# A change to a kernel

A Trainium2 kernel in raw Bass. Each change is traced through the code before it is run; then its result is given, and at the end why.

## The inputs

From the reference program:

~~~python
kernel_name = 'mk_decoder_preln_d4_seqx_r8_1fc3be'
~~~

The reference program's inputs, by name, type and shape:

~~~text
x: float32 [4, 256, 256]
ctx_1024: float32 [4, 256, 128]
fside_BxS2xS2_0: float32 [4, 256, 256]
fside_BxSx2_0: float32 [4, 256, 2]
L0_attn_norm_w: float32 [256]
L0_attn_in_proj_w: float32 [6448, 256]
L0_attn_conv_w: float32 [3072, 4]
L0_attn_conv_b: float32 [3072]
L0_attn_dt_bias: float32 [48]
L0_attn_A_log: float32 [48]
L0_attn_D_param: float32 [48]
L0_attn_inner_norm_w: float32 [3072]
L0_attn_out_proj_w: float32 [256, 3072]
L0_attn_conv_state: float32 [1, 3072, 3]
L0_attn_ssm_state: float32 [1, 48, 128, 64]
L0_xattn_Wq: float32 [128, 128]
L0_xattn_bq: float32 [128]
L0_xattn_Wk: float32 [128, 128]
L0_xattn_bk: float32 [128]
L0_ffn_gate_w: float32 [256, 64]
L0_ffn_gate_proj: float32 [64, 256, 96]
L0_ffn_up_proj: float32 [64, 256, 96]
L0_ffn_down_proj: float32 [64, 96, 256]
L1_attn_Wq: float32 [256, 256]
L1_attn_bq: float32 [256]
L1_attn_Wk: float32 [256, 256]
L1_attn_bk: float32 [256]
L1_attn_Wv: float32 [256, 256]
L1_attn_bv: float32 [256]
L1_attn_Wo: float32 [256, 256]
L1_attn_bo: float32 [256]
L1_xattn_in_proj_w: float32 [256, 128]
L1_xattn_conv_w: float32 [256, 4]
L1_xattn_conv_b: float32 [256]
L1_xattn_x_proj_w: float32 [40, 256]
L1_xattn_dt_proj_w: float32 [256, 8]
L1_xattn_dt_proj_b: float32 [256]
L1_xattn_A_log: float32 [256, 16]
L1_xattn_D: float32 [256]
L1_ffn_weight: float32 [256, 256]
L1_ffn_bias: float32 [256]
L2_attn_Wq: float32 [256, 256]
L2_attn_Wk: float32 [64, 256]
L2_attn_Wv: float32 [64, 256]
L2_attn_Wo: float32 [256, 256]
L2_ffn_w_r: float32 [256]
L2_ffn_b_r: float32 []
L2_ffn_w1: float32 [256, 1024]
L2_ffn_b1: float32 [1024]
L2_ffn_w2: float32 [1024, 256]
L2_ffn_b2: float32 [256]
L3_attn_W_in: float32 [8224, 256]
L3_attn_W_out: float32 [256, 2048]
L3_attn_gamma: float32 [2048]
L3_attn_beta: float32 [2048]
L3_attn_D: float32 [32, 64]
L3_xattn_Wq: float32 [256, 256]
L3_xattn_Wkv: float32 [128, 512]
L3_xattn_Wout: float32 [256, 256]
L3_xattn_bout: float32 [256]
L3_ffn_wg: float32 [256, 8]
L3_ffn_w1: float32 [8, 128, 256]
L3_ffn_w2: float32 [8, 256, 128]
~~~

## The kernel

This version passes the check below. Parts that the changes do not touch are left out, as marked.

~~~python
from contextlib import ExitStack
import numpy as np
import concourse.bass as bass
from concourse import mybir
F32 = mybir.dt.float32
BF16 = mybir.dt.bfloat16
ALU = mybir.AluOpType
ACT = mybir.ActivationFunctionType
AX = mybir.AxisListType.X
P = 128
B = 4
S = 256
# ... lines 13 to 27 left out
class Stage:
# ... lines 29 to 32 left out
    def sem(self, *names):
        new = [self.nc.alloc_semaphore(f"{self.name}_{n}", num=SEM_BASE + len(self.sems) + i)
               for i, n in enumerate(names)]
        self.sems += new
        return new if len(new) > 1 else new[0]
    def sbuf(self, name, shape, dtype=F32):
        return self.stack.enter_context(self.nc.sbuf_tensor(f"{self.name}_{name}", shape, dtype))
# ... lines 40 to 52 left out
    def link(instruction):
        count[0] += 1
        instruction.then_inc(sem, 1)
        engine.wait_ge(sem, count[0])
        return instruction
# ... lines 58 to 63 left out
def normalize(nc, g, loads=(), rms=False, early=None, ones_in=()):
    if not rms:
        return normalize_by_halves(nc, g, loads, early, ones_in)
    res, xn, xT = g["res"], g["xn"], g["xT"]
    with Stage(nc, f"ln{g['stage']}") as st:
# ... lines 69 to 75 left out
        v_chain, var_ready, a_chain, rstd_ready, xn_ready, transposed, copied, added = st.sem(
# ... lines 77 to 80 left out
        with st.block() as block:
# ... lines 82 to 130 left out
            def _(act):
                nc.scalar.preload_act_table_set(EXP_LN)
                for turn in range(1, 2 + rms):
                    for to in ones_in[:1] if turn == 1 else ones_in[1:]:
                        n, groups = to.shape[0], to.shape[1]
# ... lines 136 to 139 left out
                    nc.scalar.activation(rstd[:, :], logv[:, :], ACT.Exp, scale=-0.5).then_inc(rstd_ready, 1)
# ... lines 141 to 145 left out
            def _(pool):
                if rms:
                    for t in range(NT):
                        pool.wait_ge(xn_ready, t + 1)
                        nc.gpsimd.tensor_tensor(res[:, t, :], res[:, t, :], xn[:, t, :], ALU.add).then_inc(added, 1)
# ... lines 151 to 159 left out
def normalize_by_halves(nc, g, loads, early, ones_in):
    res, xn, xT = g["res"], g["xn"], g["xT"]
    H = NT // 2
    with Stage(nc, f"ln{g['stage']}") as st:
# ... lines 164 to 171 left out
        stats_done, moments, root, half_root, refine, rstd, shifted, xn_v, xn_a, transposed, w_in, var_ready, log_done = st.sem(
            "stats_done", "moments", "root", "half_root", "refine", "rstd", "shifted", "xn_v", "xn_a", "transposed",
            "w_in", "var_ready", "log_done")
        with st.block() as block:
# ... lines 176 to 184 left out
            def _(dve):
                def stat(t):
                    nc.vector.bn_stats(stats[:, t, :], res[:, t, :]).then_inc(stats_done, 1)
# ... lines 188 to 192 left out
                def guess(h):
# ... lines 194 to 255 left out
            def _(act):
                nc.scalar.preload_act_table_set(EXP_LN)
                for h in range(2):
                    at = slice(h * H, (h + 1) * H)
                    act.wait_ge(var_ready, h + 1)
                    nc.scalar.activation(logv[:, at], var[:, at], ACT.Ln).then_inc(log_done, 1)
                    act.wait_ge(log_done, h + 1)
                    nc.scalar.activation(y[:, 0, at], logv[:, at], ACT.Exp, scale=-0.5).then_inc(root, 1)
                for h in range(2):
                    act.wait_ge(rstd, h + 1)
                    act.wait_ge(shifted, h + 1)
                    for t in (h * H + 2, h * H + 3):
                        nc.scalar.activation(xn[:, t, :], res[:, t, :], ACT.Identity, bias=shift[:, t:t + 1],
                                             scale=y[:, 1, t:t + 1]).then_inc(xn_a, 1)
                act.wait_ge(transposed, 2)
                nc.scalar.copy(xT[:, :, 1, :], pt[:, 1, :, 0:S])
                act.wait_ge(transposed, B)
                nc.scalar.copy(xT[:, 1, B - 1, :], pt[:, B - 1, 1, 0:S])
            @block.tensor
            def _(pe):
                for b in range(B):
# ... lines 277 to 280 left out
                    for k in range(KT):
                        for t in range(ST):
                            last = nc.tensor.transpose(pt[:, b, k, t * P:(t + 1) * P],
                                                       xn[:, ST * b + t, k * P:(k + 1) * P], g["ident"][:, :])
# ... lines 285 to 287 left out
HQ = 16
# ... lines 289 to 291 left out
def mamba2(nc, g):
    I = g["in"]
    with Stage(nc, "l0w") as wst:
# ... lines 295 to 298 left out
        heads = wst.sbuf("heads", [L0_H, 2])
        pick = wst.sbuf("pick", [102, P], BF16)
        rowsL = wst.sbuf("rowsL", [102, 2, L0_HQ, S], BF16)
        rowsR = wst.sbuf("rowsR", [102, 2, L0_HQ, S], BF16)
        normalize(nc, g, [(heads[:, :], I["l0_heads"]), (w_in[:, :, :], I["l0_w_in"]), (chan[:, :, :], I["l0_chan"]),
                          (pick[:, :], I["l0_pick"])],
# ... lines 305 to 311 stand in the diff
    U = B * L0_J
    FIRST, END = -4, U + 8
    NROWS = 6
# ... lines 315 to 341 left out
    with Stage(nc, "l0") as st:
# ... lines 343 to 347 left out
        dec = st.sbuf("dec", [P, 2, 2, SC])
        ec = st.sbuf("ec", [P, 2, S])
        gg = st.sbuf("gg", [P, 2, SC])
# ... lines 351 to 355 left out
        m3 = st.sbuf("m3", [P, 2, SC])
# ... lines 357 to 362 left out
        dt, bT, hc = xn[0:L0_H, 0:6, :], xn[:, 6, :], xn[:, 7, :]
# ... lines 364 to 366 left out
        pd = st.psum("pd", [P, 2, 512])
        ph = st.psum("ph", [P, 512])
        py = st.psum("py", [P, 512])
        po = st.psum("po", [P, 512])
        (h0_in, w_out_in, rows, pool_chain, neg_exp, neg_done) = st.sem(
            "h0_in", "w_out_in", "rows", "pool_chain", "neg_exp", "neg_done")
        (x_proj, ident_done, edge_done, tap_done, th_done, xf_done, pt_written, pt_read, pd_done, ph_done,
         dec_done, ec_done, gg_done, hc_done, xd_done, py_done, y_done, sq_done, sum_done, z_done, thz_done,
         sz_done, yg_done, out_done, sg_done) = st.sem(
            "x_proj", "ident_done", "edge_done", "tap_done", "th_done", "xf_done", "pt_written", "pt_read", "pd_done",
            "ph_done", "dec_done", "ec_done", "gg_done", "hc_done", "xd_done", "py_done", "y_done", "sq_done",
            "sum_done", "z_done", "thz_done", "sz_done", "yg_done", "out_done", "sg_done")
        (dt_act, dt_dve, split_done, ms_done, log_done, guess, v_chain, res_done) = st.sem(
            "dt_act", "dt_dve", "split_done", "ms_done", "log_done", "guess", "v_chain", "res_done")
        EDGE = 7
        with st.block() as block:
            @block.sync
            def _(sp):
                sp.dma_start(h0[:, :], I["l0_h0"]).then_inc(h0_in, 16)
                for b in range(B):
                    sp.wait_ge(split_done, b + 1)
                    if b >= 2:
                        sp.wait_ge(ph_done, (b - 1) * L0_J)
                    for i in range(3):
                        sp.dma_start(rowsR[i:i + 97:32, b % 2, :, :], cs[:, i, :]).then_inc(rows, 16)
                        sp.dma_start(rowsL[i + 3:i + 100:32, b % 2, :, :], cs[:, 3 + i, :]).then_inc(rows, 16)
# ... lines 393 to 398 left out
            def _(pe):
# ... lines 400 to 402 left out
                def project(out, c0, w, b):
                    for k in range(KT):
                        last = nc.tensor.matmul(out, w_in[:, k, c0:c0 + w], xT[:, k, b, :],
                                                start=(k == 0), stop=(k == KT - 1))
                    return last
                for n in range(FIRST, END):
# ... lines 409 to 413 left out
                    if has(u):
# ... lines 415 to 417 left out
                        for t in range(ST):
                            last = nc.tensor.transpose(pt[:, t * P:(t + 1) * P], xf[:, u % RX, t * P:(t + 1) * P],
                                                       ident[:, :])
                        last.then_inc(pt_written, 1)
                        if j == 0:
                            pe.wait_ge(rows, 16 * NROWS * (b + 1))
                        if u >= 1:
                            pe.wait_ge(dec_done, u)
                            pe.wait_ge(ec_done, u)
                            pe.wait_ge(hc_done, u)
                        heads2 = (2 * j, 2 * j + 1)
                        left, right = rowsL[:, b % 2, :, :], rowsR[:, b % 2, :, :]
# ... lines 430 to 445 stand in the diff
                                         start=True, stop=True).then_inc(ph_done, 1)
                    u = n - 3
                    if has(u):
                        b, j = divmod(u, L0_J)
                        pe.wait_ge(gg_done, u + 1)
                        if u >= 1:
                            pe.wait_ge(y_done, u)
                        for e in range(2):
                            half = slice(e * L0_HD, (e + 1) * L0_HD)
                            nc.tensor.matmul(py[half, 0:S], xtok[:, u % 2, 0, half], gg[:, e, 0:S],
                                             start=True, stop=False)
                        for e in range(2):
                            half = slice(e * L0_HD, (e + 1) * L0_HD)
                            last = nc.tensor.matmul(py[half, P:S], xtok[:, u % 2, 1, half], gg[:, e, S:SC],
# ... lines 460 to 465 left out
                    if has(u):
# ... lines 467 to 470 left out
                        if j == 0 and b >= 1:
                            pe.wait_ge(res_done, ST * b)
# ... lines 473 to 501 left out
            def _(act):
                nc.scalar.activation(neg_a[:, :], heads[:, 1:2], ACT.Exp).then_inc(neg_exp, 1)
                for n in range(FIRST, END):
# ... lines 505 to 510 left out
                    if has(n):
# ... lines 512 to 516 left out
                        nc.scalar.activation(acc[:, n % RA, :], px[:, 0:S], ACT.Identity,
                                             bias=chan[:, n % L0_J, 4:5], scale=chan[:, n % L0_J, 3:4]
# ... lines 519 to 526 left out
                    if has(u):
# ... lines 528 to 530 left out
                        nc.scalar.copy(xtok[:, u % 2, :, :], pt[:, 0:S].rearrange("p (t c) -> p t c", t=ST)
                                       ).then_inc(pt_read, 1)
                        act.wait_ge(pd_done, u + 1)
                        if u >= 2:
                            act.wait_ge(gg_done, u - 1)
                            act.wait_ge(hc_done, u - 1)
                        nc.scalar.activation(dec[:, u % 2, :, :], pd[:, :, 0:SC], ACT.Exp).then_inc(dec_done, 1)
                        act.wait_ge(ph_done, u + 1)
                        nc.scalar.activation(ec[:, u % 2, :], ph[:, 0:S], ACT.Exp).then_inc(ec_done, 1)
                    u = n - 4
                    if has(u):
                        b, j = divmod(u, L0_J)
                        act.wait_ge(y_done, u + 1)
                        if j == 0:
                            if b >= 2:
                                act.wait_ge(res_done, ST * (b - 1))
# ... lines 547 to 555 left out
                    if has(u):
# ... lines 557 to 559 left out
                        nc.scalar.activation(thz[:, u % 2, :], pz[:, 0:S], ACT.Tanh, scale=0.5).then_inc(thz_done, 1)
# ... lines 561 to 564 left out
                    if b is not None:
                        if 3 in ks:
                            if b >= 1:
                                act.wait_ge(split_done, b)
                            nc.scalar.activation(dt[:, 0, :], pt[0:L0_H, S:2 * S], ACT.Identity,
                                                 bias=heads[:, 0:1]).then_inc(pt_read, 1)
                        if 4 in ks:
                            act.wait_ge(pt_read, pt_at["element", n - 1] + 1)
                            nc.scalar.activation(dt[:, 1, :], dt[:, 0, :], ACT.Abs).then_inc(dt_act, 1)
                        if 5 in ks:
                            act.wait_ge(dt_act, 3 * b + 1)
                            nc.scalar.activation(dt[:, 2, :], dt[:, 1, :], ACT.Exp, scale=-1.0).then_inc(dt_act, 1)
# ... lines 577 to 582 left out
                        if 12 in ks:
                            if b >= 2:
                                act.wait_ge(gg_done, (b - 1) * L0_J)
                            nc.scalar.copy(m3[:, b % 2, 0:S], pt[:, S:2 * S]).then_inc(pt_read, 1)
                        if 14 in ks:
                            nc.scalar.copy(m3[:, b % 2, S:SC], pt[:, S:S + P]).then_inc(pt_read, 1)
                    if bn is not None and kn == 4:
                        nc.scalar.copy(small[:, 0, :], pt[:, S:S + ST]).then_inc(pt_read, 1)
                    if (b is not None and 6 in ks) or (bn is not None and kn == 6):
                        nc.scalar.preload_act_table_set(EXP_LN)
                        if b is not None:
                            act.wait_ge(dt_act, 3 * b + 2)
                            nc.scalar.activation(dt[:, 3, :], dt[:, 2, :], ACT.Ln, bias=1.0).then_inc(dt_act, 1)
                        if bn is not None:
                            act.wait_ge(ms_done, bn + 1)
                            nc.scalar.activation(small[:, 2, :], small[:, 1, :], ACT.Ln).then_inc(log_done, 1)
                            act.wait_ge(log_done, bn + 1)
                            nc.scalar.activation(small[:, 3, :], small[:, 2, :], ACT.Exp,
                                                 scale=-0.5).then_inc(guess, 1)
# ... lines 602 to 638 left out
            def _(dve):
                link = in_order(dve, v_chain)
                dt_steps = [0]
                def dt_link(instruction):
                    dt_steps[0] += 1
                    instruction.then_inc(dt_dve, 1)
# ... lines 645 to 650 left out
                for n in range(FIRST, END):
                    b, k = norm_step(n)
                    if b is not None and k == 7:
                        dve.wait_ge(guess, b + 1)
                        newton_rsqrt(nc, link, small[:, 3, :], small[:, 1, :], small[:, 4, :])
                        dve.wait_ge(out_done, (b + 1) * L0_J)
                        for t in range(ST):
                            nc.vector.scalar_tensor_tensor(
                                out=res4(res)[:, b, t, :], in0=po[:, t * D:(t + 1) * D], scalar=small[:, 3, t:t + 1],
                                in1=res4(res)[:, b, t, :], op0=ALU.mult, op1=ALU.add).then_inc(res_done, 1)
                    v = n - 3
                    if has(v):
                        bv, jv = divmod(v, L0_J)
                        dve.wait_ge(ec_done, v + 1)
                        if v >= 1:
                            dve.wait_ge(xd_done, v)
# ... lines 667 to 677 stand in the diff
                    w = n - 4
                    if has(w):
                        dve.wait_ge(thz_done, w + 1)
# ... lines 681 to 711 left out
                    if b is not None and k == 5:
                        dve.wait_ge(pt_read, pt_at["element", n - 1] + 1)
                        nc.vector.tensor_scalar(small[:, 1, :], small[:, 0, :], 1.0 / L0_I, LN_EPS, ALU.mult,
                                                ALU.add).then_inc(ms_done, 1)
                    b, ks = dt_step(n)
                    for k in ks:
                        if k == 8:
                            dve.wait_ge(dt_act, 3 * b + 3)
# ... lines 720 to 723 left out
                        else:
                            dve.wait_ge(dt_dve, dt_steps[0])
# ... lines 726 to 745 left out
                        if k == 17:
                            nc.vector.tensor_scalar(cs[:, 5, :], cs[:, 2, :], -1.0, None,
                                                    ALU.mult).then_inc(split_done, 1)
def res4(res):
    return res[:, :, :].rearrange("p (b t) d -> p b t d", b=B)
def warm_up(nc, out, identb, maskT, n=WARM_UP):
    for _ in range(n):
        nc.tensor.matmul(out, identb[:, :], maskT[:, :], start=True, stop=True)
# ... lines 754 to 760 left out
    nc.vector.tensor_scalar(parts[4], parts[1], -1.0, None, ALU.mult)
    nc.vector.tensor_scalar(parts[5], parts[2], -1.0, None, ALU.mult).then_inc(done, 1)
# ... lines 763 to 779 stand in the diff
    with Stage(nc, "l0xw") as wst:
        w = wst.sbuf("w", [CTX, 2, CTX])
        bias = wst.sbuf("bias", [CTX, 2])
        normalize(nc, g, [(w[:, :, :], I["l0x_w"]), (bias[:, :], I["l0x_b"]), (g["ctxT"][:, :, :], I["ctxT"])])
        with Stage(nc, "l0x") as st:
# ... lines 785 to 792 left out
            proj, qk_done, energy, max_done, att_done, v_chain, scaled, transp, attT_done, mixed, added = st.sem(
                "proj", "qk_done", "energy", "max_done", "att_done", "v_chain", "scaled", "transp", "attT_done",
                "mixed", "added")
            with st.block() as block:
                @block.tensor
                def _(pe):
                    for b in range(B + 1):
# ... lines 800 to 813 left out
                        if b >= 1:
# ... lines 815 to 818 left out
                            for m in range(KT):
                                for n in range(KT):
                                    last = nc.tensor.transpose(pT[:, i % 2, n, m * P:(m + 1) * P],
                                                               att[:, i % 2, m, n * P:(n + 1) * P], g["ident"][:, :])
# ... lines 823 to 856 left out
                def _(dve):
                    link = in_order(dve, v_chain)
                    for b in range(B + 1):
# ... lines 860 to 868 left out
                        if b >= 1:
                            dve.wait_ge(mixed, b)
                            now = res4(res)[:, b - 1, :, :]
                            nc.vector.tensor_tensor(now, now, po[:, (b - 1) % 2, :, :], ALU.add).then_inc(added, 1)
MOE_E, MOE_F, MOE_N, MOE_RING = 64, 96, 48, 6
MOE_BIG = 2.0 ** 63
def mixture(nc, g):
    res, xT, I = g["res"], g["xT"], g["in"]
    TOK = B * S
    with Stage(nc, "moe") as wst:
# ... lines 879 to 886 left out
        with Stage(nc, "moee") as st:
# ... lines 888 to 924 left out
            logits, v_chain, shifted, prob_done, xb_done, zeroed = st.sem(
                "logits", "v_chain", "shifted", "prob_done", "xb_done", "zeroed")
            (cast, g_done, u_done, g_read, u_read, exp_done, one_plus, ln_done, inv_done, gated, h_done,
             o_done, o_act, o_dve, used, summed, rounded) = st.sem(
                "cast", "g_done", "u_done", "g_read", "u_read", "exp_done", "one_plus", "ln_done",
                "inv_done", "gated", "h_done", "o_done", "o_act", "o_dve", "used", "summed", "rounded")
            with st.block() as block:
# ... lines 932 to 939 left out
                def _(pool):
# ... lines 941 to 952 left out
                    for i in range(U):
                        pool.wait_ge(exp_done, i + 1)
# ... lines 955 to 994 left out
                def _(act):
                    for k in range(KT):
                        nc.scalar.copy(xb[:, k, :], xT[:, k, :, :].rearrange("p b s -> p (b s)")).then_inc(xb_done, 1)
                    act.wait_ge(shifted, 1)
                    nc.scalar.activation(prob[:, :, :], rest[:, :, :], ACT.Exp).then_inc(prob_done, 1)
                    for i in range(U + LAG):
                        if i < U:
# ... lines 1002 to 1007 left out
                            nc.scalar.activation(ex[:, i % 4, :], gb[:, i % 4, :], ACT.Exp,
                                                 scale=-1.0).then_inc(exp_done, 1)
# ... lines 1010 to 1017 left out
                        if 1 <= i <= U:
# ... lines 1019 to 1024 left out
                            nc.scalar.activation(ex[:, j % 4, :], lx[:, j % 2, :], ACT.Exp,
                                                 scale=-1.0).then_inc(inv_done, 1)
# ... lines 1027 to 1117 left out
def project_heads(nc, g, name, items, v, stacks, qparts, kparts, HD, carried, tables_of=()):
# ... lines 1119 to 1122 left out
    heads, hd = vaug.shape[2], vaug.shape[3] - 1
    with Stage(nc, name) as st:
# ... lines 1125 to 1132 left out
        proj, taken, qf_done, split_done, v_chain, v_proj, v_done = st.sem(
# ... lines 1134 to 1138 left out
        with st.block() as block:
# ... lines 1140 to 1164 left out
            def _(act):
                slots = [(stack, n) for n in range(stacks[0].shape[1]) for stack in stacks]
                for u in steps:
# ... lines 1168 to 1185 left out
                    if u < len(slots):
                        stack, n = slots[u]
                        flat = stack[:, n, :, :].rearrange("p h t -> p (h t)").bitcast(F32)
                        nc.scalar.activation(flat, g["ones"][:, 0:1].broadcast_to([P, flat.shape[1]]), ACT.Copy,
                                             scale=0.0).then_inc(cleared, 1)
# ... lines 1191 to 1201 left out
            def _(dve):
# ... lines 1203 to 1216 left out
                def rotate(u):
                    (w, ws, bias, tables, src, out), half = units[u]
                    width = w.shape[2]
                    now = qf[0:width, u % 2, :]
# ... lines 1221 to 1229 left out
                def split(u):
                    (w, ws, bias, tables, src, out), half = units[u]
                    width = w.shape[2]
                    now = qf[0:width, u % 2, :]
# ... lines 1234 to 1275 left out
def attend(nc, g, name, H, HD, NKV, causal, scale, qparts, kparts, stacks, vaug, w_out, b_out, carried):
    res, ident, identb = g["res"], g["ident"], g["identb"]
# ... lines 1278 to 1288 left out
    with Stage(nc, name) as st:
# ... lines 1290 to 1320 left out
        with st.block() as block:
# ... lines 1322 to 1373 left out
                            last = nc.tensor.matmul(pS[:, at % 2, k, q0:q0 + P], identb[:, :], g["maskT"][:, :],
                                                    start=False, stop=True)
# ... lines 1376 to 1437 left out
            def _(act):
                for i in STEPS:
                    at = i - LAG
                    if 0 <= at < N:
# ... lines 1442 to 1444 left out
                        if causal:
                            nc.scalar.activation(ex[:, at % XR, 0, :], pS[:, at % 2, 0, :], ACT.Exp, scale=scale)
                            nc.scalar.activation(ex[:, at % XR, 1, P:S], pS[:, at % 2, 1, P:S], ACT.Exp,
                                                 scale=scale).then_inc(exp_done, 1)
# ... lines 1449 to 1534 left out
    I, xT = g["in"], g["xT"]
# ... lines 1536 to 1552 left out
    I, xT = g["in"], g["xT"]
# ... lines 1554 to 1573 left out
    I, xT = g["in"], g["xT"]
# ... lines 1575 to 1610 left out
        link(nc.vector.scalar_tensor_tensor(out=out, in0=turns[:, :], scalar=-PI_A, in1=ang[:, :],
                                            op0=ALU.mult, op1=ALU.add))
# ... lines 1613 to 1621 left out
    res, xn, I = g["res"], g["xn"], g["in"]
# ... lines 1623 to 1631 left out
            exp_done = st.sem("exp_done")
# ... lines 1633 to 1855 left out
                            last = nc.tensor.matmul(py[:, n, :], g["ident"][:, :], hc[:, i % R, q, :],
                                                    start=(c == 0 and n == 0 and q == 0),
                                                    stop=(c == NCH - 1 and n == M1_ET - 1 and q == CH - 1))
# ... lines 1859 to 1862 left out
def ternary(nc, g):
    res, xT, I = g["res"], g["xT"], g["in"]
    with Stage(nc, "l1fw") as wst:
# ... lines 1866 to 1868 left out
        with Stage(nc, "l1f") as st:
# ... lines 1870 to 1875 left out
            v_chain, q_done, turned, qT_done, outp, added, summed = st.sem(
# ... lines 1877 to 1919 left out
def half_tokens(nc, g, ahead):
    res, xT, I = g["res"], g["xT"], g["in"]
    with Stage(nc, "l2fw") as wst:
# ... lines 1923 to 1928 left out
        before = wst.sbuf("before", [P, ST, S])
        normalize(nc, g, [(w_r[:, :, :], I["l2f_wr"]), (b_r[:, :], I["l2f_br"]), (before[:, :, :], I["before"]),
                          (w1[:, :, :], I["l2f_w1"]), (b1[:, :], I["l2f_b1"])])
        with Stage(nc, "l2f") as st:
# ... lines 1933 to 1966 left out
            with st.block() as block:
# ... lines 1968 to 1995 left out
                            nc.tensor.transpose(po[0:NT, 0, 0:P], score[:, :], g["ident"][:, :]).then_inc(turned, 1)
# ... lines 1997 to 2014 left out
                def _(act):
# ... lines 2016 to 2020 left out
                    for n in range(2):
                        act.wait_ge(angle, n + 1)
                        nc.scalar.activation(rope[:, n, :], rope[:, n, :], ACT.Sin,
                                             scale=1.0 if n == 0 else meta[:, 1:2]).then_inc(sine, 1)
                @block.vector
                def _(dve):
# ... lines 2027 to 2033 left out
                    for t in range(NT):
                        now = row[:, (t // ST) * S:(t // ST + 1) * S]
# ... lines 2036 to 2057 left out
def top_experts(nc, g):
    res, xT, I = g["res"], g["xT"], g["in"]
# ... lines 2060 to 2160 left out
def quant_experts(nc, g):
    res, xT, I, ctxT = g["res"], g["xT"], g["in"], g["ctxT"]
    ident, identb, ones = g["ident"], g["identb"], g["ones"]
    LAST = 2 * B - 1
    with Stage(nc, "l2xw") as wst:
        wgu = wst.sbuf("wgu", [P, KT, B, S])
        normalize(nc, g, [(wgu[:, :, :, :], I["l2x_gu"])])
        with Stage(nc, "l2x") as st:
# ... lines 2169 to 2209 left out
            with st.block() as block:
# ... lines 2211 to 2296 left out
                def _(act):
                    def root(n, m):
                        act.wait_ge(ratio, n + 1)
                        nc.scalar.activation(m[1], m[0], ACT.Ln).then_inc(log_done, 1)
                        act.wait_ge(log_done, n + 1)
                        nc.scalar.activation(m[2], m[1], ACT.Exp, scale=0.5).then_inc(guess, 1)
                    def scale(u, n):
                        for k in range(kts(u)):
                            last = nc.scalar.activation(sc[:, u, n, k, :], source(u, n, k), ACT.Copy,
                                                        scale=factor(u, n, k))
# ... lines 2307 to 2318 left out
                    def sigmoid(u):
                        act.wait_ge(h_done, u + 1)
                        nc.scalar.activation(sig[:, u, :, :], h[:, u, :, 0:EXP_I], ACT.Exp,
                                             scale=-1.0).then_inc(exp_done, 1)
                        act.wait_ge(exp_done, u + 1)
# ... lines 2324 to 2326 left out
                        nc.scalar.activation(sig[:, u, :, :], sig[:, u, :, :], ACT.Exp,
                                             scale=-1.0).then_inc(sig_done, 1)
# ... lines 2329 to 2498 left out
L3_G = L3_H // HQ
def half_tokens_then_mamba3(nc, g):
    with Stage(nc, "l3w") as wst:
# ... lines 2502 to 2510 left out
        rowsL = wst.sbuf("rowsL", [38, HQ, S], BF16)
        rowsR = wst.sbuf("rowsR", [38, HQ, S], BF16)
        g["stage"] = 9
        normalize(nc, g, early=(w_in_in, 16), ones_in=(rowsL, rowsR))
# ... lines 2515 to 2521 stand in the diff
            mamba3_ends(nc, g, "l3c", m, b, b + 1)
        mamba3_heads(nc, g, "l3h", m)
# ... lines 2524 to 2530 stand in the diff
    SC = S + P
    with Stage(nc, name) as st:
        bc = st.sbuf("bc", [P, 2, 2, S])
# ... lines 2534 to 2538 left out
        dec = st.sbuf("dec", [P, 2, 2, SC])
        gg = st.sbuf("gg", [P, 2, 2, SC])
# ... lines 2541 to 2543 left out
        pd = st.psum("pd", [P, 2, 512])
        py = st.psum("py", [P, 512])
        ptr = st.psum("ptr", [P, 512])
        (bc_proj, bc_done, z_done, sig_done, sz_done, xtr, xd_done, cb_done, diff_done, exp_done, g_done, y_done,
# ... lines 2548 to 2553 stand in the diff
                for j in range(L3_J + 1):
                    if j < L3_J:
# ... lines 2556 to 2559 left out
                                last = nc.tensor.matmul(pbc[:, n * S:(n + 1) * S],
                                                        w_in[:, k, c0 + j * P:c0 + (j + 1) * P], xin[:, k, :],
                                                        start=(k == 0), stop=(k == KT - 1))
# ... lines 2563 to 2570 stand in the diff
                            last = nc.tensor.matmul(pz[:, 0:S], w_in[:, k, ZC + j * P:ZC + (j + 1) * P],
                                                    xin[:, k, :], start=(k == 0), stop=(k == KT - 1))
                        last.then_inc(z_done, 1)
                        if j >= 1:
                            pe.wait_ge(xd_done, j)
                        for t in range(ST):
                            last = nc.tensor.transpose(ptr[:, t * P:(t + 1) * P], xtok[:, t, j * P:(j + 1) * P],
                                                       ident[:, :])
# ... lines 2579 to 2582 left out
                        for e in range(2):
# ... lines 2584 to 2586 left out
                            last = nc.tensor.matmul(pc[:, e, S:SC], bt[:, P:S], ct[:, P:S], start=True, stop=True)
                        last.then_inc(cb_done, 1)
                    if j >= 1:
# ... lines 2590 to 2593 left out
                        for e in range(2):
# ... lines 2595 to 2597 left out
                            nc.tensor.matmul(py[rows_, 0:S], xtok[:, 0, cols], gg[:, i % 2, e, 0:S],
                                             start=True, stop=False)
                            last = nc.tensor.matmul(py[rows_, P:S], xtok[:, 1, cols], gg[:, i % 2, e, S:SC],
# ... lines 2601 to 2603 left out
            def _(act):
                for j in range(L3_J):
                    act.wait_ge(bc_proj, j + 1)
                    if j >= 2:
                        act.wait_ge(cb_done, j - 1)
                    nc.scalar.copy(bc[:, j % 2, :, :], pbc[:, :].rearrange("p (n t) -> p n t", n=2)
                                   ).then_inc(bc_done, 1)
                    act.wait_ge(diff_done, j + 1)
                    if j >= 2:
                        act.wait_ge(g_done, j - 1)
                    nc.scalar.activation(dec[:, j % 2, :, :], pd[:, :, 0:SC], ACT.Exp).then_inc(exp_done, 1)
                    act.wait_ge(z_done, j + 1)
                    if j >= 2:
                        act.wait_ge(sz_done, j - 1)
                    nc.scalar.activation(sig[:, j % 2, :], pz[:, 0:S], ACT.Tanh,
                                         scale=0.5).then_inc(sig_done, 1)
# ... lines 2620 to 2622 left out
                    nc.scalar.activation(xd[:, j % 2, :], ptr[:, 0:S], ACT.Copy,
                                         scale=chan[:, j, 0:1]).then_inc(xd_done, 1)
# ... lines 2625 to 2628 left out
                    nc.gpsimd.tensor_tensor(yz[:, j, :], ys[:, j % 2, :], sz[:, j % 2, :],
                                            ALU.mult).then_inc(yz_done, 1)
            @block.vector
# ... lines 2632 to 2644 stand in the diff
                        nc.vector.tensor_tensor(gg[:, j % 2, :, :], dec[:, j % 2, :, :], pc[:, :, 0:SC],
                                                ALU.mult).then_inc(g_done, 1)
                    if 1 <= j <= L3_J:
# ... lines 2648 to 2653 left out
                    if j >= 2:
                        i = j - 2
                        dve.wait_ge(yz_done, i + 1)
                        if i == 0:
                            nc.vector.tensor_tensor(squares[:, :], yz[:, i, :], yz[:, i, :],
                                                    ALU.mult).then_inc(summed, 1)
                        else:
# ... lines 2661 to 2664 left out
                            nc.vector.tensor_tensor(squares[:, :], squares[:, :], sq[:, i % 2, :],
                                                    ALU.add).then_inc(summed, 1)
def mamba3_ends(nc, g, name, m, end, start):
    res, xT = g["res"], g["xT"]
    w_in, w_out, gw, rowsL, rowsR = m["w_in"], m["w_out"], m["gw"], m["rowsL"], m["rowsR"]
    xin, xtok, yz, squares = m["xin"], m["xtok"], m["yz"], m["squares"]
    XC, ZC, BC, CC, AC = L3_COLS
    NQ = L3_I // 512
    with Stage(nc, name) as st:
# ... lines 2674 to 2681 left out
        (x_in, a_proj, a_exp, v_chain, split_done, rows, proj, taken, used, var_ready, a_chain, guess, scaled,
         gw_ready) = st.sem(
            "x_in", "a_proj", "a_exp", "v_chain", "split_done", "rows", "proj", "taken", "used", "var_ready",
            "a_chain", "guess", "scaled", "gw_ready")
        with st.block() as block:
            @block.gpsimd
            def _(pool):
                if start is not None:
                    nc.gpsimd.tensor_copy(xin[:, :, :], xT[:, :, start, :]).then_inc(x_in, 1)
# ... lines 2691 to 2722 left out
            def _(act):
                if start is not None:
                    act.wait_ge(a_proj, 1)
                    nc.scalar.activation(al[:, 0, :], pa[0:L3_H, 0:S], ACT.Exp).then_inc(a_exp, 1)
                if end is not None:
# ... lines 2728 to 2730 left out
                    nc.scalar.activation(small[:, 5, :], small[:, 4, :], ACT.Exp, scale=-0.5).then_inc(guess, 1)
# ... lines 2732 to 2737 left out
            def _(dve):
                link = in_order(dve, v_chain)
                if start is not None:
# ... lines 2741 to 2743 left out
                    split_rows(nc, link, al[:, 1, :], al[:, 0, :], al[:, 2, :], [cs[:, n, :] for n in range(6)],
                               split_done)
                if end is not None:
# ... lines 2747 to 2752 left out
                    dve.wait_ge(guess, 1)
                    newton_rsqrt(nc, link, small[:, 5, :], small[:, 3, :], small[:, 6, :])
                    link(nc.vector.tensor_scalar(small[:, 7, :], small[:, 0, :], -1.0, None, ALU.mult))
                    for t in range(ST):
                        link(nc.vector.scalar_tensor_tensor(out=tmp[:, t, :], in0=gw[:, 0, :],
                                                            scalar=small[:, 7, t:t + 1], in1=po[:, t, 0:D],
                                                            op0=ALU.mult, op1=ALU.add))
                        link(nc.vector.scalar_tensor_tensor(out=tmp[:, t, :], in0=tmp[:, t, :],
                                                            scalar=small[:, 5, t:t + 1], in1=gw[:, 1, :],
# ... lines 2762 to 2767 stand in the diff
            def _(sp):
                if start is not None:
                    sp.wait_ge(split_done, 1)
                    for q in range(L3_G):
                        for n in range(3):
                            at = 32 * q + n
                            of = slice(q, L3_H, L3_G)
                            sp.dma_start(rowsR[at:at + 1, :, :], cs[of, n, :]).then_inc(rows, 16)
                            sp.dma_start(rowsL[at + 3:at + 4, :, :], cs[of, 3 + n, :]).then_inc(rows, 16)
                    sp.wait_ge(rows, 16 * 6 * L3_G)
STAGES = {0: mamba2, 1: context_mix, 2: mixture, 3: causal_attention, 4: mamba1, 5: ternary, 6: rotary_attention,
          7: quant_experts, 8: half_tokens_then_mamba3, 10: positional_cross, 11: top_experts}
def lay_out(inputs):
# ... lines 2781 to 2786 left out
    def by_dim(heads, hd):
        n = min(P // hd, heads)
        at = np.arange(heads * hd).reshape(heads // n, n, hd)
# ... lines 2790 to 2802 left out
    o = {
        "x": np.ascontiguousarray(v["x"]),
        "ident": np.eye(P, dtype=np.float32),
        "identb": np.eye(P, dtype=np.float32).astype(bf16),
        "maskT": np.where(i[:, None] > i[None, :], NEG, 0.0).astype(bf16),
# ... lines 2808 to 2874 left out
def load_context(nc, g):
    with Stage(nc, "context") as st:
        loaded = st.sem("loaded")
# ... lines 2878 to 2882 left out
def build(nc, I, out, stages=range(12)):
    ctx = ExitStack()
    g = {"in": I}
    def sbuf(name, shape, dtype=F32):
        return ctx.enter_context(nc.sbuf_tensor(name, shape, dtype))
    with ctx:
# ... lines 2889 to 2891 left out
        g["parts"] = [nc.dram_tensor(f"parts_{n}", (3, D, B * S), BF16, kind="Internal").ap() for n in "qk"]
# ... lines 2893 to 2900 left out
        with Stage(nc, "start") as st:
            loaded = st.sem("loaded")
            with st.block() as block:
# ... lines 2904 to 2907 left out
                def _(sp):
                    sp.dma_start(res[:, :, :], I["x"].rearrange("b (t p) d -> p (b t) d", p=P)).then_inc(loaded, 16)
                    sp.dma_start(g["ident"][:, :], I["ident"]).then_inc(loaded, 16)
                    sp.dma_start(g["identb"][:, :], I["identb"]).then_inc(loaded, 16)
                    sp.dma_start(g["maskT"][:, :], I["maskT"]).then_inc(loaded, 16)
# ... lines 2913 to 2922 left out
        with Stage(nc, "end") as st:
            stored = st.sem("stored")
            with st.block() as block:
                @block.sync
                def _(sp):
                    sp.dma_start(out.rearrange("b (t p) d -> p (b t) d", p=P), res[:, :, :]).then_inc(stored, 16)
                    sp.wait_ge(stored, 16)
def kernel(**inputs):
# ... lines 2931 to 2934 left out
    I = {name: nc.dram_tensor(f"in_{name}", a.shape, mybir.dt.from_np(a.dtype), kind="ExternalInput").ap()
# ... lines 2936 to 2940 left out
~~~

## The check

Each version is built for the chip and then run in the instruction-level simulator with its race detector on. The run must end, and the outputs must be finite and agree with the reference within bounds. A version can fail by a data race, a semaphore race, a deadlock, NaN or inf, wrong values, a read of memory that it has not written, or a refusal by the build. The simulator fills memory that was never written with NaN and refuses most reads of bytes that still belong to an earlier tile. The race detector takes semaphore waits and drains, with what follows from them, as order. Queue order serves between TensorE's matmuls and transposes, except in the row-tile case below; on another engine it does not order a compute instruction's write after an earlier compute instruction's read, whatever the distance. It also counts as data races, when nothing orders them, two engines on one PSUM bank and 32-partition quadrant, reads included; two matmuls from different row tiles of one tiling mode into one bank and quadrant; and two Pool instructions in which different Q7 cores both read or both write the same 16 partitions, the cores being counted from each operand's start partition. A wait on an engine's compute instruction covers its earlier compute instructions. Most reads of SBUF or PSUM bytes last written under another tensor's name are refused, padding included.

## Change 1, to the kernel above

~~~diff
--- before.py
+++ after.py
@@ -305,7 +305,7 @@
                   rms=True, ones_in=[rows[:, slot, :, :] for slot in range(2) for rows in (rowsL, rowsR)])
         mamba2_stream(nc, g, w_in, w_out, h0, chan, heads, pick, rowsL, rowsR)
 def mamba2_stream(nc, g, w_in, w_out, h0, chan, heads, pick, rowsL, rowsR):
-    res, xT, xn, ident, identb, maskT = g["res"], g["xT"], g["xn"], g["ident"], g["identb"], g["maskT"]
+    res, xT, xn, ident, maskT = g["res"], g["xT"], g["xn"], g["ident"], g["maskT"]
     I = g["in"]
     SC = S + P
     XC, BC, CC, DT = L0_I, 2 * L0_I, 2 * L0_I + L0_N, 2 * L0_I + 2 * L0_N
@@ -430,16 +430,12 @@
                         pairs = [(pd[:, e, :], row3(left, h, L0_G, 6), row3(right, h, L0_G, 6))
                                  for e, h in enumerate(heads2)]
                         for out, lhs, rhs in pairs:
-                            nc.tensor.matmul(out[:, 0:S], lhs[:, 0:P], rhs, start=True, stop=False)
+                            nc.tensor.matmul(out[:, 0:S], lhs[:, 0:P], rhs, start=True, stop=True)
                         for out, lhs, rhs in pairs:
-                            nc.tensor.matmul(out[:, S:SC], lhs[:, P:S], rhs[:, P:S], start=False, stop=False)
+                            last = nc.tensor.matmul(out[:, S:SC], lhs[:, P:S], rhs[:, P:S], start=True, stop=True)
+                        last.then_inc(pd_done, 1)
                         two = slice(64 * (j % 2), 64 * (j % 2) + 35)
                         nc.tensor.matmul(ph[:, 0:S], pick[two, :], right[two, j // 2, :], start=True, stop=True)
-                        for out, lhs, rhs in pairs:
-                            last = nc.tensor.matmul(out[:, 0:SC].rearrange("p (n c) -> p n c", c=P)[:, 0:3:2, :],
-                                                    identb[:, :], maskT[:, None, :].broadcast_to([P, 2, P]),
-                                                    start=False, stop=True)
-                        last.then_inc(pd_done, 1)
                         if u == 0:
                             pe.wait_ge(h0_in, 16)
                         nc.tensor.matmul(ph[:, S:2 * S], h0[:, j * P:(j + 1) * P], cT[:, b % 2, :],
@@ -667,11 +663,15 @@
                         nc.vector.tensor_tensor(hc[:, :], ec[:, v % 2, :], ph[:, S:2 * S], ALU.mult).then_inc(hc_done, 1)
                         if jv == 0:
                             dve.wait_ge(pt_read, m3_ready(bv))
+                            now = m3[:, bv % 2, :].rearrange("p (n c) -> p n c", c=P)[:, 0:3:2, :]
+                            link(nc.vector.scalar_tensor_tensor(
+                                out=now, in0=maskT[:, None, :].broadcast_to([P, 2, P]), scalar=-1.0, in1=now,
+                                op0=ALU.is_ge, op1=ALU.mult))
                         if v >= 1:
                             dve.wait_ge(py_done, v)
-                        nc.vector.tensor_tensor(gg[:, :, :], dec[:, v % 2, :, :],
-                                                m3[:, bv % 2, None, :].broadcast_to([P, 2, SC]),
-                                                ALU.mult).then_inc(gg_done, 1)
+                        nc.vector.scalar_tensor_tensor(out=gg[:, :, :], in0=dec[:, v % 2, :, :], scalar=1.0,
+                                                       in1=m3[:, bv % 2, None, :].broadcast_to([P, 2, SC]),
+                                                       op0=ALU.min, op1=ALU.mult).then_inc(gg_done, 1)
                     if has(n):
                         dve.wait_ge(edge_done, n + 1)
                         tap(n, 0)
@@ -763,17 +763,12 @@
 def row3(rows, h, groups, n=3):
     at = 32 * (h % groups)
     return rows[at:at + n, h // groups, :]
-def log_decays(nc, outs, rowsL, rowsR, heads, groups, identb, maskT, last_rows=()):
+def log_decays(nc, outs, rowsL, rowsR, heads, groups):
     pairs = [(out, row3(rowsL, h, groups, 6), row3(rowsR, h, groups, 6)) for out, h in zip(outs, heads)]
     for out, left, right in pairs:
-        nc.tensor.matmul(out[:, 0:S], left[:, 0:P], right, start=True, stop=False)
+        nc.tensor.matmul(out[:, 0:S], left[:, 0:P], right, start=True, stop=True)
     for out, left, right in pairs:
-        nc.tensor.matmul(out[:, S:S + P], left[:, P:S], right[:, P:S], start=False, stop=False)
-    for out, lhs, rhs in last_rows:
-        nc.tensor.matmul(out, lhs, rhs, start=True, stop=True)
-    for out, left, right in pairs:
-        last = nc.tensor.matmul(out.rearrange("p (n c) -> p n c", c=P)[:, 0:3:2, :], identb[:, :],
-                                maskT[:, None, :].broadcast_to([P, 2, P]), start=False, stop=True)
+        last = nc.tensor.matmul(out[:, S:S + P], left[:, P:S], right[:, P:S], start=True, stop=True)
     return last
 def context_mix(nc, g):
     res, xT, I = g["res"], g["xT"], g["in"]
@@ -2515,7 +2510,7 @@
         m = {"w_in": w_in, "w_out": w_out, "chan": chan, "gw": gw, "sums": sums, "rowsL": rowsL, "rowsR": rowsR,
              "xin": wst.sbuf("xin", [P, KT, S]), "xtok": wst.sbuf("xtok", [P, ST, L3_I]),
              "yz": wst.sbuf("yz", [P, L3_J, S]),
-             "squares": wst.sbuf("squares", [P, S])}
+             "squares": wst.sbuf("squares", [P, S]), "past": wst.sbuf("past", [P, P], BF16)}
         mamba3_ends(nc, g, "l3s", m, None, 0)
         with nc.Fori(0, B - 1) as b:
             mamba3_heads(nc, g, "l3b", m)
@@ -2524,7 +2519,7 @@
         mamba3_ends(nc, g, "l3e", m, B - 1, None)
 L3_COLS = [n * L3_I for n in range(5)]
 def mamba3_heads(nc, g, name, m):
-    ident, identb, maskT = g["ident"], g["identb"], g["maskT"]
+    ident, past = g["ident"], m["past"]
     w_in, chan, rowsL, rowsR = m["w_in"], m["chan"], m["rowsL"], m["rowsR"]
     xin, xtok, yz, squares = m["xin"], m["xtok"], m["yz"], m["squares"]
     XC, ZC, BC, CC, AC = L3_COLS
@@ -2548,6 +2543,7 @@
          ys_done, yz_done, sq_done, summed) = st.sem(
             "bc_proj", "bc_done", "z_done", "sig_done", "sz_done", "xtr", "xd_done", "cb_done", "diff_done",
             "exp_done", "g_done", "y_done", "ys_done", "yz_done", "sq_done", "summed")
+        masked = st.sem("masked")
         with st.block() as block:
             @block.tensor
             def _(pe):
@@ -2563,8 +2559,8 @@
                         last.then_inc(bc_proj, 1)
                         if j >= 1:
                             pe.wait_ge(exp_done, j)
-                        log_decays(nc, [pd[:, e, 0:SC] for e in range(2)], rowsL, rowsR, (2 * j, 2 * j + 1), L3_G,
-                                   identb, maskT).then_inc(diff_done, 1)
+                        log_decays(nc, [pd[:, e, 0:SC] for e in range(2)], rowsL, rowsR, (2 * j, 2 * j + 1),
+                                   L3_G).then_inc(diff_done, 1)
                         if j >= 1:
                             pe.wait_ge(sz_done, j)
                         for k in range(KT):
@@ -2632,13 +2628,19 @@
             def _(dve):
                 for j in range(L3_J + 2):
                     if j < L3_J:
+                        dve.wait_ge(exp_done, j + 1)
+                        for e in range(2):
+                            now = dec[:, j % 2, e, :].rearrange("p (n c) -> p n c", c=P)[:, 0:3:2, :]
+                            nc.vector.scalar_tensor_tensor(
+                                out=now, in0=now, scalar=1.0, in1=past[:, None, :].broadcast_to([P, 2, P]),
+                                op0=ALU.min, op1=ALU.mult).then_inc(masked, 1)
                         dve.wait_ge(sig_done, j + 1)
                         if j >= 2:
                             dve.wait_ge(yz_done, j - 1)
                         nc.vector.scalar_tensor_tensor(out=sz[:, j % 2, :], in0=sig[:, j % 2, :], scalar=1.0,
                                                        in1=pz[:, 0:S], op0=ALU.add,
                                                        op1=ALU.mult).then_inc(sz_done, 1)
-                        dve.wait_ge(exp_done, j + 1)
+                        dve.wait_ge(masked, 2 * j + 2)
                         dve.wait_ge(cb_done, j + 1)
                         if j >= 2:
                             dve.wait_ge(y_done, j - 1)
@@ -2762,6 +2764,7 @@
                                                             op0=ALU.mult, op1=ALU.add))
                         nc.vector.tensor_tensor(res4(res)[:, end, t, :], res4(res)[:, end, t, :], tmp[:, t, :], ALU.add)
                 if end is None:
+                    nc.vector.tensor_scalar(m["past"][:, :], g["maskT"][:, :], -1.0, None, ALU.is_ge)
                     dve.wait_ge(gw_ready, 1)
                     nc.vector.tensor_copy(gw[:, :, :], po[:, :, 0:D])
             @block.sync
~~~

### Trace

1. The diff, hunk by hunk.
 - Hunk 1: `mamba2_stream` drops the local `identb`.
 - Hunk 2: on PE, the `pd` matmuls become two closed groups per head, the two mask matmuls go, and `pd_done` moves onto the second `out[:, S:SC]` matmul, ahead of the `ph` matmul.
 - Hunk 3: on DVE, a linked in-place mask of `m3[:, bv % 2]` is added at `jv == 0`, and `gg` becomes min(dec, 1) times m3.
 - Hunk 4: `log_decays` loses its mask matmuls and three parameters.
 - Hunk 5: tile `past` [128, 128] BF16 is added to the `l3w` stage.
 - Hunks 6 to 8: `mamba3_heads` takes `past`, gains semaphore `masked`, and calls `log_decays` with six arguments.
 - Hunk 9: DVE masks two blocks of `dec` in place, and the `exp_done` wait moves ahead of `sig_done`.
 - Hunk 10: `mamba3_ends` writes `past` when `end is None`.

2. Does a second `start=True` in the same bank destroy the first block? `pd` is [P, 2, 512] F32, so each e owns one 2 KiB bank. For u = 0 the order is e0 columns 0:256, e1 columns 0:256, e0 256:384, e1 256:384. The Trainium skill's PSUM page says a first matmul clears written-bits over the bank and quadrants, not data. Nothing accumulates onto columns 0:256 afterwards, so the cleared bits are never consulted. All 384 columns that `pd[:, :, 0:SC]` reads have been written.

3. Do different row tiles meet in one bank? `row3` takes rows at 32*(h % groups), six of them. `rowsL` has 102 rows, which fits four groups.
 - At j = 0 the heads are 0 and 1: rows 0 to bank 0, rows 32 to bank 1. Both matmuls of a head come from one row tile.
 - At j = 1 the heads are 2 and 3: rows 64 to bank 0, rows 96 to bank 1.
 - Between them stands `pe.wait_ge(dec_done, u)`. ACT incremented it after waiting for `pd_done`, and that wait covers the earlier matmuls.
 - In mamba3 `rowsL` has 38 rows, so two groups: rows 0 always go to bank 0 and rows 32 to bank 1.
No bank is shared by two row tiles without a wait.

4. The removed matmuls had full-height rows and stood between `ph[:, 0:S]` and `ph[:, S:2 * S]`. The first uses a 35-row slice, a 64-row tile at 0 or 64. The second uses `h0`, whose height is left out. The visible text moves neither, and the next u reaches `ph` only after `ec_done` and `hc_done`. If `h0` spans 128 rows, the two are not different row tiles of one tiling mode. That height rests on an unprinted line. The second `start=True` leaves the first block's data, as in step 2.

5. Who waits on the moved `pd_done`? ACT waits `pd_done >= u + 1`, reads `pd`, then waits `ph_done >= u + 1`. The count is still one per u. SP's rewrite of `rowsR`/`rowsL` waits `ph_done >= (b - 1) * L0_J`. That increment stays on the last `ph` matmul, later in PE order than all reads of those rows, so the reads are still covered.

6. The `m3` mask.
 - For bv = 0, DVE waits `pt_read >= m3_ready(0)`. The body of `m3_ready` is left out, but the original `gg` already needed both ACT copies, 0:S and S:SC, at this place.
 - The view takes blocks 0 and 2 of three 128-column blocks: [P, 2, 128], matching the broadcast `maskT`.
 - (maskT >= -1) is 0 where key i > query j, provided NEG is below -1, and 1 elsewhere. Block 1 holds keys 0:128 against queries 128:256, all allowed, and correctly stays.
 - The VectorE page warns that a read after a write on the same engine is not safe by queue order. `link` increments `v_chain` and waits its running count, so the mask is complete before `gg`.

7. Can ACT overwrite `m3` under the mask, or the mask overwrite an older reader? For b = 2 ACT waits `gg_done >= L0_J`, meaning every product of batch 0 has finished, and the mask of batch 0 precedes them all. In the other direction, the mask of batch 2 waits for ACT's copies, which followed those products. For b = 0 and 1 the slots are fresh. The mask is applied once per batch, at jv = 0, and is 0/1.

8. The new `gg`: dec [P, 2, 384] with min 1.0, times `m3` broadcast. Future entries have positive log decay and may overflow to +inf in Exp. min gives 1, and 1 times the masked 0 is 0, so inf never meets 0 directly. Allowed entries are at most 1 apart from rounding. `gg_done` and the `py_done` wait are unchanged.

9. `past`: who writes it before the first read? `mamba3_ends(..., "l3s", m, None, 0)` has `end is None`, so DVE runs the `tensor_scalar` over all 128x128. The first reader is `mamba3_heads` "l3b", in a later block. `gw` is handed over in the same way, by an uncounted DVE copy at the end of the same block. The block-end order itself lies in unprinted lines. The later ends have `end` = b or B - 1 and do not rewrite it. Growth is 256 bytes per partition; the total cannot be formed.

10. `mamba3_heads` on DVE, by hand.
 - j = 0: wait `exp_done` 1, two masks bring `masked` to 2, wait `sig_done` 1, sz, wait `masked` 2, gg.
 - j = 1: the waits are 2 and `masked` 4. The last trip waits 2*L3_J, equal to the increments made.
 - j = 2: ACT rewrote slot 0 only after `g_done >= 1`, and DVE's mask follows `exp_done >= 3`. The in-place write is therefore ordered after gg(0)'s read.
The two masks touch disjoint e.

11. Does the earlier `exp_done` wait close a cycle? ACT issues the dec Exp before the tanh of the same j, so exp(j) never needs sz(j). PE's `log_decays(j)` needs `exp_done` j and comes before its `sz_done` wait. No cycle forms. `masked` is registered through `st.sem`, so it joins `self.sems` with the others; the loop reset is unprinted.

12. Operand legality: all new operands start at partition 0, on VectorE, in SBUF. PSUM inputs are not added. BF16 beside F32 inputs is converted by the fp32 datapath.

13. Remaining doubts. Unprinted lines of the two functions might still name a dropped local (`identb` in both, `maskT` in `mamba3_heads`); nothing printed does. The unmasked Exp may produce inf in `dec`. It is clipped before any sum, but a check on every intermediate value would see it, and whether it overflows depends on unprinted inputs.

14. Weighing: no race, deadlock or wrong value follows from the printed lines. The riskiest new access is the in-place `m3` mask, closed by `link` and by ACT's `gg_done` wait. The overflow in `dec` is the main residual risk, closed for the outputs by `op0=ALU.min`. The forecast is a pass, with a non-finite intermediate as the likeliest alternative.

Verdict before the run: it passes the check (chance of passing: 66 in 100).

### Result

The version produced NaN or inf.

~~~text
NonfiniteError: dt.float32@l0_pd_set:[[1024, 128], [512, 2], [1, 384]]_acted has 3210 nonfinite elements, 3.265380859375%
~~~

## Why change 1 failed

Another version passed the same check. Against the failing version (the hunks that bear on the fault; 3 others are left out):

~~~diff
--- before.py
+++ after.py
@@ -376,8 +376,8 @@
             "x_proj", "ident_done", "edge_done", "tap_done", "th_done", "xf_done", "pt_written", "pt_read", "pd_done",
             "ph_done", "dec_done", "ec_done", "gg_done", "hc_done", "xd_done", "py_done", "y_done", "sq_done",
             "sum_done", "z_done", "thz_done", "sz_done", "yg_done", "out_done", "sg_done")
-        (dt_act, dt_dve, split_done, ms_done, log_done, guess, v_chain, res_done) = st.sem(
-            "dt_act", "dt_dve", "split_done", "ms_done", "log_done", "guess", "v_chain", "res_done")
+        (dt_act, dt_dve, split_done, ms_done, log_done, guess, v_chain, res_done, clipped) = st.sem(
+            "dt_act", "dt_dve", "split_done", "ms_done", "log_done", "guess", "v_chain", "res_done", "clipped")
         EDGE = 7
         with st.block() as block:
             @block.sync
@@ -422,7 +422,7 @@
                         if j == 0:
                             pe.wait_ge(rows, 16 * NROWS * (b + 1))
                         if u >= 1:
-                            pe.wait_ge(dec_done, u)
+                            pe.wait_ge(clipped, u)
                             pe.wait_ge(ec_done, u)
                             pe.wait_ge(hc_done, u)
                         heads2 = (2 * j, 2 * j + 1)
@@ -530,9 +530,13 @@
                         if u >= 2:
                             act.wait_ge(gg_done, u - 1)
                             act.wait_ge(hc_done, u - 1)
-                        nc.scalar.activation(dec[:, u % 2, :, :], pd[:, :, 0:SC], ACT.Exp).then_inc(dec_done, 1)
+                        nc.scalar.activation(dec[:, u % 2, :, :], pd[:, :, 0:SC], ACT.Relu, scale=-1.0
+                                             ).then_inc(clipped, 1)
                         act.wait_ge(ph_done, u + 1)
                         nc.scalar.activation(ec[:, u % 2, :], ph[:, 0:S], ACT.Exp).then_inc(ec_done, 1)
+                        act.wait_ge(clipped, u + 1)
+                        nc.scalar.activation(dec[:, u % 2, :, :], dec[:, u % 2, :, :], ACT.Exp, scale=-1.0
+                                             ).then_inc(dec_done, 1)
                     u = n - 4
                     if has(u):
                         b, j = divmod(u, L0_J)
@@ -661,6 +665,7 @@
                         if v >= 1:
                             dve.wait_ge(xd_done, v)
                         nc.vector.tensor_tensor(hc[:, :], ec[:, v % 2, :], ph[:, S:2 * S], ALU.mult).then_inc(hc_done, 1)
+                        dve.wait_ge(dec_done, v + 1)
                         if jv == 0:
                             dve.wait_ge(pt_read, m3_ready(bv))
                             now = m3[:, bv % 2, :].rearrange("p (n c) -> p n c", c=P)[:, 0:3:2, :]
@@ -669,9 +674,9 @@
                                 op0=ALU.is_ge, op1=ALU.mult))
                         if v >= 1:
                             dve.wait_ge(py_done, v)
-                        nc.vector.scalar_tensor_tensor(out=gg[:, :, :], in0=dec[:, v % 2, :, :], scalar=1.0,
-                                                       in1=m3[:, bv % 2, None, :].broadcast_to([P, 2, SC]),
-                                                       op0=ALU.min, op1=ALU.mult).then_inc(gg_done, 1)
+                        nc.vector.tensor_tensor(gg[:, :, :], dec[:, v % 2, :, :],
+                                                m3[:, bv % 2, None, :].broadcast_to([P, 2, SC]),
+                                                ALU.mult).then_inc(gg_done, 1)
                     if has(n):
                         dve.wait_ge(edge_done, n + 1)
                         tap(n, 0)
@@ -2604,7 +2609,7 @@
                         act.wait_ge(cb_done, j - 1)
                     nc.scalar.copy(bc[:, j % 2, :, :], pbc[:, :].rearrange("p (n t) -> p n t", n=2)
                                    ).then_inc(bc_done, 1)
-                    act.wait_ge(diff_done, j + 1)
+                    act.wait_ge(masked, 2 * j + 2)
                     if j >= 2:
                         act.wait_ge(g_done, j - 1)
                     nc.scalar.activation(dec[:, j % 2, :, :], pd[:, :, 0:SC], ACT.Exp).then_inc(exp_done, 1)
@@ -2628,19 +2633,18 @@
             def _(dve):
                 for j in range(L3_J + 2):
                     if j < L3_J:
-                        dve.wait_ge(exp_done, j + 1)
+                        dve.wait_ge(diff_done, j + 1)
                         for e in range(2):
-                            now = dec[:, j % 2, e, :].rearrange("p (n c) -> p n c", c=P)[:, 0:3:2, :]
-                            nc.vector.scalar_tensor_tensor(
-                                out=now, in0=now, scalar=1.0, in1=past[:, None, :].broadcast_to([P, 2, P]),
-                                op0=ALU.min, op1=ALU.mult).then_inc(masked, 1)
+                            now = pd[:, e, 0:SC].rearrange("p (n c) -> p n c", c=P)[:, 0:3:2, :]
+                            nc.vector.tensor_tensor(now, now, maskT[:, None, :].broadcast_to([P, 2, P]),
+                                                    ALU.min).then_inc(masked, 1)
                         dve.wait_ge(sig_done, j + 1)
                         if j >= 2:
                             dve.wait_ge(yz_done, j - 1)
                         nc.vector.scalar_tensor_tensor(out=sz[:, j % 2, :], in0=sig[:, j % 2, :], scalar=1.0,
                                                        in1=pz[:, 0:S], op0=ALU.add,
                                                        op1=ALU.mult).then_inc(sz_done, 1)
-                        dve.wait_ge(masked, 2 * j + 2)
+                        dve.wait_ge(exp_done, j + 1)
                         dve.wait_ge(cb_done, j + 1)
                         if j >= 2:
                             dve.wait_ge(y_done, j - 1)
~~~

The message names the ScalarE result of reading `l0_pd`, shape 128 x 2 x 384 = 98304; 3210 of these are nonfinite (3.265%). That is `nc.scalar.activation(dec[:, u % 2, :, :], pd[:, :, 0:SC], ACT.Exp)`.

Before the change, matmuls of `identb` with `maskT` added the mask to `pd` ahead of this Exp, which protected the same line. Change 1 deleted them, so forbidden entries (key after query) keep a positive log decay. An fp32 exponential overflows above about 88.7, so the larger ones become inf. Which u it was is not printed. `op0=ALU.min` and the zeroed `m3` act only afterwards. The message decides: the result of the Exp itself is inspected, and inf there fails, even if no output holds it.

The repair clips before the exponential: `ACT.Relu, scale=-1.0`, then `ACT.Exp, scale=-1.0`. The result is exp(min(x, 0)), never above 1, a real cure. `clipped` and the new `dec_done` wait order the extra pass. In `mamba3_heads`, min with `maskT` is applied to `pd` before Exp; that place had the same exposure, likely, but the run stopped earlier.

On a chip, min(inf, 1) is 1 and the masked factor is 0, so by the code's arithmetic only the checker objects; not run.

The trace in hindsight. Step 8 reached the place: "Future entries have positive log decay and may overflow to +inf in Exp. min gives 1". It then closed the matter on the product in `gg`, assuming that only what leaves the clip counts. The check lists "NaN or inf" among the failures without limiting it to the outputs, and the message shows that the result of this Exp is inspected, so `dec` itself had to be finite. Step 13 noticed this and left it as a doubt about inputs; step 14 ranked it as the likeliest alternative to a pass instead of as the finding.

The printed code pointed the other way. The old mask entered `pd` before Exp, and the new `op0=ALU.min` with 1.0 serves only entries whose exponential exceeds 1, and the log decay of such an entry accumulates over as many as 127 tokens within a block.

Step 10 checked the counts of `masked` but not the values: `dec` there is likewise exponentiated before `past` removes anything. The trace's other closings are not contradicted by the message.

To carry over. When a mask added before an exponential is replaced by a clip or a zero factor after it, bound the exponential's input over the masked entries too; a later min does not keep the intermediate finite for a check that inspects it.
